# A change to a kernel

A Trainium2 kernel in Tile for eight cores. Each change is traced through the code before it is run; then its result is given, and at the end why.

## The inputs

From the reference program:

~~~python
kernel_name = 'mk_xattn_ffn_d1_seqx_r4_3c2c3c'
~~~

The reference program's inputs, by name, type and shape, before any split over the cores:

~~~text
x: bfloat16 [16, 256, 256]
ctx_1024: bfloat16 [16, 256, 256]
L0_xattn_ifgate_w: bfloat16 [16, 768]
L0_xattn_ifgate_b: bfloat16 [16]
L0_xattn_outnorm_w: bfloat16 [256]
L0_ffn_w1_w: bfloat16 [1024, 256]
L0_ffn_w1_s: bfloat16 [1024]
L0_ffn_w2_w: bfloat16 [1024, 256]
L0_ffn_w2_s: bfloat16 [1024]
L0_ffn_h1_w: bfloat16 [1024, 1024]
L0_ffn_h1_s: bfloat16 [1024]
L0_ffn_h2_w: bfloat16 [1024, 1024]
L0_ffn_h2_s: bfloat16 [1024]
L0_ffn_w3_w: bfloat16 [256, 1024]
L0_ffn_w3_s: bfloat16 [256]
~~~

## The kernel

This version passes the check below. Parts that the changes do not touch are left out, as marked.

~~~python
import ml_dtypes
import numpy as np
import concourse.bass as bass
import concourse.tile as tile
from concourse import mybir
from concourse.replica_groups import get_cc_xor_peer_info
BF = mybir.dt.bfloat16
F32 = mybir.dt.float32
I32 = mybir.dt.int32
AF = mybir.ActivationFunctionType
ALU = mybir.AluOpType
AX = mybir.AxisListType
CORES = ("core_a", "core_b", "hbm")
GROUPS = [list(range(8))]
def input_shard_spec():
    return {
        "x": (CORES, None, None),
        "ctx_1024": (CORES, None, None),
        "L0_ffn_w1_w": (CORES, None),
        "L0_ffn_w2_w": (CORES, None),
        "L0_ffn_h1_w": (CORES, None),
        "L0_ffn_h2_w": (CORES, None),
# ... lines 23 to 30 stand in the diff
    diag = (k[:, None] // 32 == (np.arange(132) // 33)[None, :]).astype(np.float32)
    sel = -((k[:, None] % 32 == np.arange(16)[None, :]) & (k[:, None] < 80)).astype(np.float32)
    return np.concatenate([sel, diag], axis=1).astype(ml_dtypes.bfloat16)
def kernel(tc, ins, outs):
    nc = tc.nc
    out = outs[0]
    x, ctx = ins["x"], ins["ctx_1024"]
    V, S, G, T = nc.vector, nc.scalar, nc.gpsimd, nc.tensor
    LN_SC = float(-0.5 * np.log(32.0))
    with (
        tc.tile_pool(name="sb", bufs=1) as sb,
        tc.tile_pool(name="wk", bufs=2) as wk,
        tc.tile_pool(name="psd", bufs=4, space=bass.MemoryType.PSUM) as psd,
        tc.tile_pool(name="psg", bufs=1, space=bass.MemoryType.PSUM) as psg,
        tc.tile_pool(name="psm", bufs=3, space=bass.MemoryType.PSUM) as psm,
    ):
        def mbank(shape, dt=F32):
            return psm.tile(shape, dt, name="mb", tag="mb")
        def dbank(shape, dt=F32):
            return psd.tile(shape, dt, name="db", tag="db")
        ctl = nc.inline_tensor(_consts(), name="ctl")
        x_sb = sb.tile([128, 4, 256], BF, name="x_sb")
        ctx_sb = sb.tile([128, 4, 256], BF, name="ctx_sb")
        cl = sb.tile([128, 148], BF, name="cl")
        gw = sb.tile([16, 768], BF, name="gw")
        gbias = sb.tile([128, 16], BF, name="gbias")
        w12n = sb.tile([128, 2, 256], BF, name="w12n")
# ... lines 58 to 84 stand in the diff
            G.affine_select(out=t[:], in_=t[:], pattern=[[step, 128]], compare_op=cmp, fill=off, base=base, channel_multiplier=mult)
            return t[:]
        ident = affine("ident", BF, 1.0, 0.0, -1, 1, 0, ALU.is_equal)
        maskn = affine("maskn", BF, 0.0, -30000.0, 1, -1, 0, ALU.is_ge)
        upper = affine("upper", F32, 1.0, 0.0, 1, -1, 0, ALU.is_ge)
        identf = affine("identf", F32, 1.0, 0.0, -1, 1, 0, ALU.is_equal)
        last = affine("last", F32, 1.0, 0.0, 0, 1, -127, ALU.is_equal)
        def const(name, shape, dt, value):
            t = sb.tile(shape, dt, name=name)
            V.memset(t[:], value)
            return t
        onesb = const("onesb", [128, 128], BF, 1.0)
        eps5 = const("eps5", [128, 1], F32, 1e-5)
        zero1 = const("zero1", [128, 1], F32, 0.0)
        mhalf = const("mhalf", [128, 8], F32, -0.5)
        neg15 = const("neg15", [128, 1], F32, -15.0)
        lnsc = const("lnsc", [128, 1], F32, LN_SC)
        onesf = const("onesf", [128, 128], F32, 1.0)
        ninf = const("ninf", [16, 256], F32, -3.0e38)
        a3 = const("a3", [128, 2, 80], BF, 0.0)
        mS = const("mS", [128, 256], BF, 0.0)
        aS = const("aS", [128, 256], BF, 0.0)
        nident = sb.tile([128, 128], BF, name="nident")
        V.tensor_scalar(out=nident[:], in0=ident, scalar1=-1.0, scalar2=None, op0=ALU.mult)
        vaug = sb.tile([128, 4, 8, 33], BF, name="vaug")
        V.memset(vaug[:, :, :, 32:33], 1.0)
        w12mine = sb.tile([128, 4, 128], BF, name="w12mine")
        h1mine = sb.tile([128, 8, 128], BF, name="h1mine")
        h2mine = sb.tile([128, 8 * 128 + 256], BF, name="h2mine")
        w12all = sb.tile([128, 8, 4, 128], BF, name="w12all")
        h1all = sb.tile([128, 8, 8, 128], BF, name="h1all")
        h2all = sb.tile([128, 8, 8 * 128 + 256], BF, name="h2all")
# ... lines 117 to 119 left out
        with (
            tc.collective(
                replica_groups=GROUPS, shared_outs=[w12all[:], h1all[:], h2all[:], stage[:]], sems=7
            ) as cc,
        ):
            sems = cc.sems
            ms = tc.manual_schedule(engines={E.PE, E.Activation, E.DVE, E.Pool})
            ms.__enter__()
            def exchange(k, dst, src, pattern):
                inc = cc.remote_dma_broadcast_einops(dst, src, remote_sem=sems[k], repeat=pattern)
                cc.wait_inc(sems[k], inc, acquire=[dst])
            order = [(0, 0), (0, 1), (1, 0), (1, 1)]
            xT = sb.tile([128, 2, 512], BF, name="xT")
            kT = sb.tile([128, 2, 512], BF, name="kT")
            gwT = sb.tile([128, 6, 16], BF, name="gwT")
            st = sb.tile([128, 4, 6], F32, name="st")
            mv = sb.tile([128, 4, 2], F32, name="mv")
# ... lines 137 to 146 stand in the diff
                remask(dps[b, i], warm)
            def remask(dp, warm=True):
                T.matmul(out=dp, lhsT=ident, rhs=maskn.unsqueeze(1).unsqueeze(1).to_broadcast([128, 2, 2, 128]), start=True, stop=warm)
            wbs = [mbank([128, 512])]
            def warm(n):
# ... lines 152 to 170 stand in the diff
            for g in range(2):
                pk = mbank([128, 512], BF) if g == 0 else dbank([128, 512], BF)
                for t in range(4):
                    T.transpose(out=pk[:, t * 128 : t * 128 + 128], in_=ctx_sb[:, t, g * 128 : g * 128 + 128], identity=ident)
                if g:
                    V.tensor_copy(out=kT[:, g, :], in_=pk[:])
                else:
                    S.copy(out=kT[:, g, :], in_=pk[:])
            S.activation(out=rs[:], in_=mv[:, :, 1], func=AF.Ln, bias=eps5[:])
            S.activation(out=rs[:], in_=rs[:], func=AF.Exp, scale=-0.5)
            gx = mbank([128, 5, 16])
            for c in range(2):
                T.matmul(out=gx[:, 4, :], lhsT=onesb[:], rhs=gwT[:, c, :], start=c == 0, stop=c == 1)
            for jb, (j, b) in enumerate(order):
                tok = (b * 2 + j) * 128
                for c in range(2):
                    T.matmul(out=gx[:, jb, :], lhsT=xT[:, c, tok : tok + 128], rhs=gwT[:, c, :], start=c == 0, stop=c == 1)
            gk = mbank([128, 4, 16])
            for jb, (j, b) in enumerate(order):
                tok = (b * 2 + j) * 128
                for n, c in enumerate((2, 4, 3, 5)):
                    T.matmul(out=gk[:, jb, :], lhsT=kT[:, c % 2, tok : tok + 128], rhs=gwT[:, c, :], start=n == 0, stop=n == 3)
            gs = sb.tile([128, 4, 16], F32, name="gs")
            pkb = sb.tile([128, 4, 16], F32, name="pkb")
            q_sb = sb.tile([128, 4, 256], BF, name="q_sb")
            def qnorm(t):
                jb = 2 * (t % 2) + t // 2
                V.tensor_scalar(out=q_sb[:, t, :], in0=x_sb[:, t, :], scalar1=mv[:, jb, 0:1], scalar2=rs[:, jb : jb + 1],
# ... lines 199 to 208 stand in the diff
            fu = sb.tile([128, 4, 8], F32, name="fu")
            S.activation(out=gs[:], in_=gs[:], func=AF.Exp, scale=2.0 / 15.0)
            S.activation(out=gs[:], in_=gs[:], func=AF.Ln, bias=1.0)
            S.activation(out=gr[:], in_=gs[:], func=AF.Exp, scale=-1.0)
            S.activation(out=fu[:], in_=gr[:, :, 8:16], func=AF.Exp, scale=30.0, bias=neg15[:])
            S.activation(out=fu[:], in_=fu[:], func=AF.Ln, bias=1.0)
            def apart(b, i, stop=False):
                for j in range(2):
                    T.matmul(out=dps[b, i][:, :, j, :], lhsT=aS[:, j * 128 : j * 128 + 128],
                             rhs=sel[:, 8 * b + i : 8 * b + i + 5 : 4, :], start=False, stop=stop and j == 1)
            def mpart(b, i, stop=False):
# ... lines 220 to 226 stand in the diff
                sl = slice(32 * i, 32 * i + 32)
                for g in range(2):
                    for j in range(2):
# ... lines 230 to 344 stand in the diff
            vws = []
            def stateweights(b):
                vw = wk.tile([128, 8, 33], BF, name="vw", tag="vw")
                G.tensor_tensor(out=vw[:], in0=vaug[:, 2 * b, :, :],
                                in1=ee[:, 8 * b : 8 * b + 8].unsqueeze(2).to_broadcast([128, 8, 33]), op=ALU.mult)
                vws.append(vw)
                G.tensor_tensor(out=qs[:, b, :].rearrange("p (h e) -> p h e", h=8), in0=q_sb[:, 2 * b + 1, :].rearrange("p (h e) -> p h e", h=8),
                                in1=ee[:, 16 + 8 * b : 24 + 8 * b].unsqueeze(2).to_broadcast([128, 8, 32]), op=ALU.mult)
            def qstrans(b):
# ... lines 354 to 376 stand in the diff
            xnT = sb.tile([128, 2, 512], BF, name="xnT")
# ... lines 378 to 396 stand in the diff
                for h in range(8):
# ... lines 398 to 413 stand in the diff
            def denom(t):
                b, j = divmod(t, 2)
                em = ee[:, 32 + 16 * j + 8 * b : 40 + 16 * j + 8 * b]
                dn = wk.tile([128, 8], F32, name="dn", tag="dn")
                V.scalar_tensor_tensor(out=dn[:], in0=num[:, t, :, 32], scalar=-1.0, in1=em, op0=ALU.mult, op1=ALU.max)
                dns[t] = dn
# ... lines 420 to 427 stand in the diff
                mss[t] = ms
            def fsum(t):
                ms = mss[t]
                f = wk.tile([128, 8], F32, name="f", tag="f")
                V.tensor_tensor(out=f[:], in0=ms[:], in1=dns[t][:], op=ALU.add)
                fs[t] = f
            def headnorm(t):
                f = fs[t]
                if t < 2:
                    S.activation(out=f[:], in_=f[:], func=AF.Ln, bias=zero1[:])
                    S.activation(out=f[:], in_=f[:], func=AF.Exp, scale=-0.5)
                else:
                    G.tensor_tensor(out=f[:], in0=f[:], in1=mhalf[:], op=ALU.pow)
            def heads(t):
                V.tensor_tensor(out=hh[:, t, :].rearrange("p (h e) -> p h e", h=8), in0=ng[:, t, :].rearrange("p (h e) -> p h e", h=8),
                                in1=fs[t][:].unsqueeze(2).to_broadcast([128, 8, 32]), op=ALU.mult)
            def addx(t):
                V.tensor_tensor(out=x1h[:, t, :], in0=hh[:, t, :], in1=x_sb[:, t, :], op=ALU.add)
            def stats(t):
                s2 = wk.tile([128, 6], F32, name="s2", tag="s2")
                V.bn_stats(out=s2[:], in_=x1h[:, t, :])
                s2s[t] = s2
            def aggr(t):
                m2 = wk.tile([128, 2], F32, name="m2", tag="m2")
                V.bn_aggr(out=m2[:], in_=s2s[t][:])
                r = wk.tile([128, 1], F32, name="r", tag="r")
                if t < 2:
                    S.activation(out=r[:], in_=m2[:, 1:2], func=AF.Ln, bias=eps5[:])
                    S.activation(out=r[:], in_=r[:], func=AF.Exp, scale=-0.5)
                else:
                    G.tensor_scalar(out=r[:], in0=m2[:, 1:2], scalar1=1e-5, scalar2=None, op0=ALU.add)
                    G.tensor_tensor(out=r[:], in0=r[:], in1=mhalf[:, 0:1], op=ALU.pow)
                m2s[t] = m2[:, 0:1]
                rss[t] = r[:]
            def residual(t0):
                heads(t0)
                addx(t0)
                heads(t0 + 1)
                stats(t0)
                addx(t0 + 1)
                aggr(t0)
                stats(t0 + 1)
                aggr(t0 + 1)
            def x1full(t):
                G.tensor_tensor(out=x1[:, t, :], in0=hh[:, t, :], in1=x_sb[:, t, :], op=ALU.add)
            pts = {}
            def xnorm(t):
                b, j = divmod(t, 2)
                V.tensor_scalar(out=xn[:, t, :], in0=x1h[:, t, :], scalar1=m2s[t],
                                scalar2=rss[t], op0=ALU.subtract, op1=ALU.mult)
                pt = mbank([128, 2, 128], BF) if t < 2 else dbank([128, 2, 128], BF)
                for g in range(2):
                    T.transpose(out=pt[:, g, :], in_=xn[:, t, g * 128 : g * 128 + 128], identity=ident)
                pts[t] = pt
            def xcopy(t):
                V.tensor_copy(out=xnT[:, :, t * 128 : t * 128 + 128], in_=pts[t][:])
            hA = sb.tile([128, 2, 8, 256], BF, name="hA")
            hB = sb.tile([128, 2, 8, 256], BF, name="hB")
            hC = sb.tile([128, 2, 8, 256], BF, name="hC")
# ... lines 487 to 525 stand in the diff
                return h2all[:, o, k * 128 : k * 128 + 128]
            def final_mm(t, z, ks):
                b, j = divmod(t, 2)
                for k in ks:
                    T.matmul(out=z[:], lhsT=hC[:, b, k, j * 128 : j * 128 + 128], rhs=h2all[:, k, 1024:1280], start=k == 0, stop=k == 7)
            def final(t, z):
                V.tensor_tensor(out=omine[:, t, :], in0=z[:], in1=x1[:, t, :], op=ALU.add)
            def hidden2_tile(j, p, split=False):
                z = dbank([128, 2, 128])
                for oi in range(2):
# ... lines 536 to 650 stand in the diff
            final_mm(2, zs[0], range(8))
            final(2, zs[0])
            hidden2_tile(1, 1)
            hidden2_tile(1, 2)
            hidden2_tile(1, 3, True)
            final_mm(3, zs[1], range(8))
            final(3, zs[1])
            ms.__exit__(None, None, None)
            for arm in tc.SwitchCoreId([E.Pool, E.SP]):
                rank = arm.logical % 8
                root = arm.logical - rank
                for t in range(4):
                    if rank:
                        peer = get_cc_xor_peer_info(arm.logical, rank, node_id_4=arm.node_id_4)
                        cc.remote_dma(stage[:, t, rank, :], omine[:, t, :], remote_sem=sems[3 + t], pid=peer.peer_pid,
                                      routing_id=peer.peer_routing_id, dma_engine_mask=peer.peer_dma_mask)
                    else:
# ... lines 668 to 674 left out
~~~

## The check

Each version is built for the chip and then run in the instruction-level simulator with its race detector on. The run must end, and the outputs must be finite and agree with the reference within bounds. A version can fail by a data race, a semaphore race, a deadlock, NaN or inf, wrong values, a read of memory that it has not written, or a refusal by the build. The simulator fills memory that was never written with NaN and refuses most reads of bytes that still belong to an earlier tile. Tile gives a tile its slot at its first write; tiles of one tag take their slots in the order in which the code first writes them, while other ready work may be reordered; a deadlock over slots is found when the kernel is built. The race detector takes semaphore waits and drains, with what follows from them, as order. Queue order serves between TensorE's matmuls and transposes, except in the row-tile case below; on another engine it does not order a compute instruction's write after an earlier compute instruction's read, whatever the distance. It also counts as data races, when nothing orders them, two engines on one PSUM bank and 32-partition quadrant, reads included; two matmuls from different row tiles of one tiling mode into one bank and quadrant; and two Pool instructions in which different Q7 cores both read or both write the same 16 partitions, the cores being counted from each operand's start partition. A wait on an engine's compute instruction covers its earlier compute instructions. Most reads of SBUF or PSUM bytes last written under another tensor's name are refused, padding included.

## Change 1, to the kernel above

~~~diff
--- before.py
+++ after.py
@@ -23,8 +23,6 @@
         "L0_ffn_w3_w": (None, CORES),
         "L0_ffn_w1_s": (CORES,),
         "L0_ffn_w2_s": (CORES,),
-        "L0_ffn_h1_s": (CORES,),
-        "L0_ffn_h2_s": (CORES,),
     }
 def _consts():
     k = np.arange(128)
@@ -58,27 +56,29 @@
         h1n = sb.tile([128, 1024], BF, name="h1n")
         h2n = sb.tile([128, 1024], BF, name="h2n")
         w3n = sb.tile([128, 2, 128], BF, name="w3n")
-        scb = sb.tile([128, 6], BF, name="scb")
+        scb = sb.tile([128, 4], BF, name="scb")
+        hs = sb.tile([16, 128], BF, name="hs")
         onw = sb.tile([128, 256], BF, name="onw")
         S.preload_act_table_set("natural_log_exp_and_others")
-        for b in range(2):
-            nc.sync.dma_start(out=x_sb[:, 2 * b : 2 * b + 2, :], in_=x[b].rearrange("(j p) d -> p j d", p=128))
+        nc.sync.dma_start(out=x_sb[:], in_=x.rearrange("b (j p) d -> p (b j) d", p=128))
         nc.sync.dma_start(out=gw[:], in_=ins["L0_xattn_ifgate_w"][:, :])
         nc.sync.dma_start(out=ctx_sb[:], in_=ctx.rearrange("b (j p) d -> p (b j) d", p=128))
         nc.sync.dma_start(out=cl[:], in_=ctl[:])
         nc.sync.dma_start(out=gbias[:], in_=ins["L0_xattn_ifgate_b"][None, :].to_broadcast([128, 16]))
         nc.sync.dma_start(out=w12n[:, 0, :], in_=ins["L0_ffn_w1_w"][:, :])
         nc.sync.dma_start(out=w12n[:, 1, :], in_=ins["L0_ffn_w2_w"][:, :])
-        for i, n in enumerate(("h1", "w1", "w2", "h2")):
+        for i, n in enumerate(("w1", "w2")):
             nc.sync.dma_start(out=scb[:, i : i + 1], in_=ins[f"L0_ffn_{n}_s"].rearrange("(p a) -> p a", a=1))
-            if i == 0:
-                nc.sync.dma_start(out=h1n[:], in_=ins["L0_ffn_h1_w"][:, :])
-        nc.sync.dma_start(out=scb[:, 4:6], in_=ins["L0_ffn_w3_s"].rearrange("(a p) -> p a", p=128))
+        nc.sync.dma_start(out=h1n[:], in_=ins["L0_ffn_h1_w"][:, :])
+        for i, n in enumerate(("h1", "h2")):
+            nc.sync.dma_start(out=hs[8 * i : 8 * i + 8, :], in_=ins[f"L0_ffn_{n}_s"].rearrange("(o p) -> o p", p=128))
+        nc.sync.dma_start(out=scb[:, 2:4], in_=ins["L0_ffn_w3_s"].rearrange("(a p) -> p a", p=128))
         nc.sync.dma_start(out=h2n[:], in_=ins["L0_ffn_h2_w"][:, :])
         nc.sync.dma_start(out=w3n[:], in_=ins["L0_ffn_w3_w"].rearrange("(a p) k -> p a k", p=128))
         nc.sync.dma_start(out=onw[:], in_=ins["L0_xattn_outnorm_w"][None, :].to_broadcast([128, 256]))
         diag = cl[:, 16:148]
-        sc = sb.tile([128, 6], F32, name="sc")
+        sc = sb.tile([128, 4], F32, name="sc")
+        hsT = sb.tile([128, 16], F32, name="hsT")
         def affine(name, dt, on, off, step, mult, base, cmp):
             t = sb.tile([128, 128], dt, name=name)
             G.memset(t[:], on)
@@ -137,10 +137,8 @@
             rs = sb.tile([128, 4], F32, name="rs")
             sel = sb.tile([128, 16, 128], BF, name="sel")
             G.tensor_copy(out=sel[:], in_=cl[:, 0:16].unsqueeze(2).to_broadcast([128, 16, 128]))
-            G.tensor_copy(out=sc[:, 0:1], in_=scb[:, 0:1])
-            G.tensor_scalar(out=h1n[:], in0=h1n[:], scalar1=sc[:, 0:1], scalar2=None, op0=ALU.mult)
+            G.tensor_copy(out=sc[:, 0:2], in_=scb[:, 0:2])
             G.tensor_copy(out=vaug[:, :, :, 0:32], in_=ctx_sb[:].rearrange("p t (h e) -> p t h e", h=8))
-            G.tensor_copy(out=sc[:, 3:6], in_=scb[:, 3:6])
             dps = {}
             def mask(b, i, warm=False):
                 dps[b, i] = dbank([128, 2, 2, 128])[:]
@@ -152,19 +150,16 @@
                 for _ in range(n):
                     T.matmul(out=wbs[-1][:], lhsT=onesb[:], rhs=onesb[:].unsqueeze(1).to_broadcast([128, 4, 128]), start=True, stop=True)
             warm(5)
-            pxs = [mbank([128, 512], BF), mbank([128, 512], BF)]
-            for b in range(2):
-                for g in range(2):
-                    for t in (2 * b, 2 * b + 1):
-                        T.transpose(out=pxs[g][:, t * 128 : t * 128 + 128], in_=x_sb[:, t, g * 128 : g * 128 + 128], identity=ident)
             for g in range(2):
-                S.copy(out=xT[:, g, :], in_=pxs[g][:])
+                px = mbank([128, 512], BF)
+                for t in range(4):
+                    T.transpose(out=px[:, t * 128 : t * 128 + 128], in_=x_sb[:, t, g * 128 : g * 128 + 128], identity=ident)
+                S.copy(out=xT[:, g, :], in_=px[:])
             pg = psg.tile([128, 6, 16], BF, name="pg", tag="gb")
             for c in range(6):
                 T.transpose(out=pg[:, c, :], in_=gw[:, c * 128 : c * 128 + 128], identity=ident[0:16, 0:16])
-            for b in range(2):
-                for j in range(2):
-                    V.bn_stats(out=st[:, 2 * j + b, :], in_=x_sb[:, 2 * b + j, :])
+            for jb, (j, b) in enumerate(order):
+                V.bn_stats(out=st[:, jb, :], in_=x_sb[:, 2 * b + j, :])
             V.tensor_copy(out=gwT[:], in_=pg[:])
             for jb in range(4):
                 V.bn_aggr(out=mv[:, jb, :], in_=st[:, jb, :])
@@ -199,10 +194,10 @@
                                 op0=ALU.subtract, op1=ALU.mult)
             V.tensor_tensor(out=gs[:], in0=gx[:, 4:5, :].to_broadcast([128, 4, 16]),
                             in1=mv[:, :, 0:1].to_broadcast([128, 4, 16]), op=ALU.mult)
+            qnorm(0)
             V.tensor_tensor(out=gs[:], in0=gx[:, 0:4, :], in1=gs[:], op=ALU.subtract)
             V.tensor_tensor(out=pkb[:], in0=gk[:], in1=gbias[:].unsqueeze(1).to_broadcast([128, 4, 16]), op=ALU.add)
             V.tensor_tensor(out=gs[:], in0=gs[:], in1=rs[:].unsqueeze(2).to_broadcast([128, 4, 16]), op=ALU.mult)
-            qnorm(0)
             V.tensor_tensor(out=gs[:], in0=gs[:], in1=pkb[:], op=ALU.add)
             qnorm(1)
             gr = sb.tile([128, 4, 16], F32, name="gr")
@@ -220,7 +215,6 @@
                 for g in range(2):
                     T.matmul(out=dps[b, i][:, g, :, :], lhsT=sel[:, 8 * b + 4 * g + i, :], rhs=mS[:], start=False, stop=stop and g == 1)
             Ss = sb.tile([128, 4, 512], BF, name="Ss")
-            S1 = sb.tile([128, 512], BF, name="S1")
             s1 = {}
             def scores(b, i):
                 sp = dbank([128, 2, 2, 128]) if b else mbank([128, 2, 2, 128])
@@ -230,115 +224,109 @@
                         tok = (2 * b + j) * 128
                         T.matmul(out=sp[:, g, j, :], lhsT=kT[sl, g, tok : tok + 128], rhs=qT[sl, g, tok : tok + 128],
                                  start=True, stop=True)
-                if b:
-                    s1[i] = sp
-                return sp[:].rearrange("p g j t -> p (g j t)")
-            def qtrans(b, pq):
+                s1[b, i] = sp[:].rearrange("p g j t -> p (g j t)")
+            def qtrans(b):
+                pq = mbank([128, 2, 256], BF)
                 for j in range(2):
                     for g in range(2):
                         T.transpose(out=pq[:, g, j * 128 : j * 128 + 128], in_=q_sb[:, 2 * b + j, g * 128 : g * 128 + 128], identity=ident)
+                return pq
             qT = sb.tile([128, 2, 512], BF, name="qT")
             mask(0, 0)
             mask(0, 1)
             mask(0, 2, True)
-            pq = mbank([128, 2, 256], BF)
-            qtrans(0, pq)
+            pq = qtrans(0)
             remask(dps[0, 2])
             remask(dps[0, 2])
             V.tensor_copy(out=qT[:, :, 0:256], in_=pq[:])
-            for i in range(3):
-                S.copy(out=Ss[:, i, :], in_=scores(0, i))
+            scores(0, 0)
+            S.copy(out=Ss[:, 0, :], in_=s1[0, 0])
+            scores(0, 1)
+            S.copy(out=Ss[:, 1, :], in_=s1[0, 1])
+            scores(0, 2)
+            S.copy(out=Ss[:, 2, :], in_=s1[0, 2])
             qnorm(2)
             qnorm(3)
-            V.tensor_copy(out=sc[:, 1:3], in_=scb[:, 1:3])
             for m in range(2):
-                V.tensor_scalar(out=w12n[:, m, :], in0=w12n[:, m, :], scalar1=sc[:, 1 + m : 2 + m], scalar2=None, op0=ALU.mult)
+                V.tensor_scalar(out=w12n[:, m, :], in0=w12n[:, m, :], scalar1=sc[:, m : 1 + m], scalar2=None, op0=ALU.mult)
             gb = psg.tile([128, 512], F32, name="gb", tag="gb")
             lp, a0, aT = gb[:, 0:32], gb[:, 64:80], gb[0:16, 128:384]
             fuf = fu[:].rearrange("p a h -> p (a h)")
             T.matmul(out=lp, lhsT=upper, rhs=fuf, start=True, stop=False)
             T.matmul(out=lp[:, 16:32], lhsT=onesf[:], rhs=fuf[:, 0:16], start=False, stop=True)
             aa = sb.tile([128, 32], F32, name="aa")
+            aaj = aa[:].rearrange("p (j h) -> p j h", j=2)
+            ar = sb.tile([128, 2, 16], F32, name="ar")
+            V.scalar_tensor_tensor(out=a3[:, :, 0:16].rearrange("p j (b h) -> p j b h", b=2),
+                                   in0=gr[:, :, 0:8].rearrange("p (j b) h -> p j b h", b=2), scalar=-30.0,
+                                   in1=lp.rearrange("p (j b h) -> p j b h", j=2, b=2), op0=ALU.mult, op1=ALU.add)
             V.scalar_tensor_tensor(out=aa[:].rearrange("p (a h) -> p a h", h=8), in0=gr[:, :, 0:8], scalar=-30.0,
                                    in1=lp.rearrange("p (a h) -> p a h", h=8), op0=ALU.mult, op1=ALU.add)
-            aaj = aa[:].rearrange("p (j h) -> p j h", j=2)
-            ar = sb.tile([128, 2, 16], F32, name="ar")
-            for j in range(2):
-                V.scalar_tensor_tensor(out=a3[:, j, 0:16].rearrange("p (b h) -> p b h", b=2), in0=gr[:, 2 * j : 2 * j + 2, 0:8], scalar=-30.0,
-                                       in1=lp[:, 16 * j : 16 * j + 16].rearrange("p (b h) -> p b h", b=2), op0=ALU.mult, op1=ALU.add)
             V.tensor_tensor(out=ar[:], in0=aaj, in1=a3[:, :, 0:16], op=ALU.subtract)
             V.tensor_copy(out=a3[:, :, 32:48], in_=ar[:])
             V.tensor_tensor(out=a3[:, :, 64:80], in0=ar[:], in1=a3[:, :, 32:48], op=ALU.subtract)
-            pwh = dbank([128, 8, 128], BF)
-            for k in range(8):
-                T.transpose(out=pwh[:, k, :], in_=h1n[:, k * 128 : k * 128 + 128], identity=ident)
+            remask(dps[0, 2])
             for j in range(2):
                 T.transpose(out=aT[:, j * 128 : j * 128 + 128], in_=aa[:, 16 * j : 16 * j + 16], identity=identf)
-            pa = mbank([80, 2, 128])
-            pw = mbank([128, 8, 128], BF)
+            V.tensor_tensor_scan(out=mS[0:16, :], data0=aT, data1=ninf[:], initial=-3.0e38, op0=ALU.max, op1=ALU.max)
+            pw = mbank([128, 4, 128], BF)
             for m in range(2):
                 for k in range(2):
                     T.transpose(out=pw[:, 2 * m + k, :], in_=w12n[:, m, k * 128 : k * 128 + 128], identity=ident)
+            pa = mbank([80, 2, 128])
             for j in range(2):
                 T.matmul(out=pa[:, j, :], lhsT=a3[:, j, :], rhs=nident[:], start=True, stop=True)
+            scores(0, 3)
+            remask(dps[0, 2], False)
             S.copy(out=aS[0:80, :], in_=pa[:].rearrange("p j t -> p (j t)"))
-            V.tensor_tensor_scan(out=mS[0:16, :], data0=aT, data1=ninf[:], initial=-3.0e38, op0=ALU.max, op1=ALU.max)
-            pq = pw[:, 4:8, :].rearrange("p (g j) t -> p g (j t)", g=2)
-            qtrans(1, pq)
-            S.copy(out=w12mine[:], in_=pw[:, 0:4, :])
+            S.copy(out=w12mine[:], in_=pw[:])
             exchange(0, w12all[:], w12mine[:], "R p k f -> S p R k f")
-            V.tensor_copy(out=qT[:, :, 256:512], in_=pq)
-            remask(dps[0, 2], False)
+            V.tensor_copy(out=Ss[:, 3, :], in_=s1[0, 3])
+            G.tensor_copy(out=sc[:, 2:4], in_=scb[:, 2:4])
+            for a in range(2):
+                G.tensor_scalar(out=w3n[:, a, :], in0=w3n[:, a, :], scalar1=sc[:, 2 + a : 3 + a], scalar2=None, op0=ALU.mult)
             Ds, Ps = {}, {}
             def decay(b, i):
                 dd = wk.tile([128, 512], BF, name="dd", tag=f"dd{i}")
                 S.activation(out=dd[:], in_=dps[b, i].rearrange("p g j t -> p (g j t)"), func=AF.Exp, bias=lnsc[:])
                 Ds[b, i] = dd
             def weigh(b, i):
-                if b and not i:
-                    src = S1[:]
-                elif b:
-                    src = s1[i][:].rearrange("p g j t -> p (g j t)")
-                else:
-                    src = Ss[:, i, :]
+                src = s1[b, i] if b else Ss[:, i, :]
                 pp = wk.tile([128, 2, 2, 128], BF, name="pp", tag=f"pp{i}")
                 V.tensor_tensor(out=pp[:].rearrange("p g j t -> p (g j t)"), in0=src, in1=Ds[b, i][:], op=ALU.mult)
                 Ps[b, i] = pp
-            sp3 = scores(0, 3)
             mpart(0, 0)
-            pm = mbank([128, 2, 16], BF)
+            apart(0, 0, True)
+            decay(0, 0)
+            pm = mbank([128, 3, 16], BF)
             for j in range(2):
                 T.transpose(out=pm[:, j, :], in_=mS[0:16, j * 128 : j * 128 + 128], identity=ident[0:16, 0:16])
-            apart(0, 0, True)
-            decay(0, 0)
+            T.transpose(out=pm[:, 2, :], in_=hs[:], identity=ident[0:16, 0:16])
             mT = sb.tile([128, 32], F32, name="mT")
-            V.tensor_copy(out=mT[:].rearrange("p (j h) -> p j h", j=2), in_=pm[:])
-            V.tensor_copy(out=h1mine[:], in_=pwh[:])
-            exchange(1, h1all[:], h1mine[:], "R p k f -> S p R k f")
+            V.tensor_copy(out=mT[:].rearrange("p (j h) -> p j h", j=2), in_=pm[:, 0:2, :])
             mpart(0, 1)
             apart(0, 1, True)
             decay(0, 1)
             T.matmul(out=a0, lhsT=last, rhs=mT[:, 0:16], start=True, stop=True)
-            V.tensor_copy(out=Ss[:, 3, :], in_=sp3)
             ee = sb.tile([128, 64], F32, name="ee")
             V.tensor_tensor(out=ee[:, 0:16], in0=aa[:, 0:16], in1=a0, op=ALU.subtract)
             V.scalar_tensor_tensor(out=ee[:, 16:32], in0=a0, scalar=LN_SC, in1=mT[:, 16:32], op0=ALU.add, op1=ALU.subtract)
             V.scalar_tensor_tensor(out=ee[:, 32:64], in0=lp, scalar=-15.0, in1=mT[:], op0=ALU.add, op1=ALU.subtract)
             S.activation(out=ee[:], in_=ee[:], func=AF.Exp)
+            V.tensor_copy(out=hsT[:], in_=pm[:, 2, :])
             mpart(0, 2)
             apart(0, 2, True)
             decay(0, 2)
-            weigh(0, 0)
-            weigh(0, 1)
-            weigh(0, 2)
             mask(0, 3)
             mpart(0, 3)
             apart(0, 3, True)
             decay(0, 3)
-            mask(1, 0)
-            mpart(1, 0)
-            apart(1, 0, True)
-            decay(1, 0)
+            weigh(0, 0)
+            weigh(0, 1)
+            weigh(0, 2)
+            pwh = dbank([128, 8, 128], BF)
+            for k in range(8):
+                T.transpose(out=pwh[:, k, :], in_=h1n[:, k * 128 : k * 128 + 128], identity=ident)
             gain = sb.tile([128, 256], BF, name="gain")
             qs = sb.tile([128, 2, 256], BF, name="qs")
             qsT = sb.tile([128, 2, 2, 128], BF, name="qsT")
@@ -354,23 +342,13 @@
                 pq = mbank([128, 2, 128], BF)
                 for g in range(2):
                     T.transpose(out=pq[:, g, :], in_=qs[:, b, g * 128 : g * 128 + 128], identity=ident)
-                V.tensor_copy(out=qsT[:, b], in_=pq[:])
+                S.copy(out=qsT[:, b], in_=pq[:])
             stateweights(0)
-            G.tensor_scalar(out=gain[:], in0=onw[:], scalar1=1.0, scalar2=None, op0=ALU.add)
-            stateweights(1)
-            pws = {}
             def h2_transposes():
                 pw = psg.tile([128, 8, 128], BF, name="ph2", tag="gb")
                 for k in range(8):
                     T.transpose(out=pw[:, k, :], in_=h2n[:, k * 128 : k * 128 + 128], identity=ident)
-                pws[2] = pw
-            def h2_send():
-                S.copy(out=h2mine[:, 0:1024], in_=pws[2][:].rearrange("p k f -> p (k f)"))
-                pw = mbank([128, 256], BF)
-                for k in range(2):
-                    T.transpose(out=pw[:, k * 128 : k * 128 + 128], in_=w3n[:, k, :], identity=ident)
-                S.copy(out=h2mine[:, 1024:1280], in_=pw[:])
-                exchange(2, h2all[:], h2mine[:], "R p f -> S p R f")
+                return pw
             x1 = sb.tile([128, 4, 256], F32, name="x1")
             x1h = sb.tile([128, 4, 256], BF, name="x1h")
             xn = sb.tile([128, 4, 256], BF, name="xn")
@@ -378,19 +356,18 @@
             num = sb.tile([128, 4, 8, 33], BF, name="num")
             hh = sb.tile([128, 4, 256], BF, name="hh")
             ng = sb.tile([128, 4, 256], BF, name="ng")
-            mss = {}
-            cbds, opb, sqs, dns, fs, s2s, m2s, rss = {}, {}, {}, {}, {}, {}, {}, {}
-            def state(b):
-                cp = mbank([128, 2, 132])
+            mss, cbds, opb, sqs, dns, fs, s2s, m2s, rss = {}, {}, {}, {}, {}, {}, {}, {}, {}
+            def state(b, bank):
+                cp = bank([128, 2, 132])
                 for g in range(2):
                     T.matmul(out=cp[:, g, :], lhsT=ctx_sb[:, 2 * b, g * 128 : g * 128 + 128],
                              rhs=vws[b][:, 4 * g : 4 * g + 4, :].rearrange("p h e -> p (h e)"), start=True, stop=True)
                 cbd = wk.tile([128, 2, 132], BF, name="cbd", tag="cbd")
                 V.tensor_tensor(out=cbd[:], in0=cp[:], in1=diag.unsqueeze(1).to_broadcast([128, 2, 132]), op=ALU.mult)
                 cbds[b] = cbd
-            def pv(t):
+            def pv(t, bank):
                 b, j = divmod(t, 2)
-                op = mbank([128, 8, 33])
+                op = bank([128, 8, 33])
                 if j:
                     for g in range(2):
                         T.matmul(out=op[:, 4 * g : 4 * g + 4, :], lhsT=qsT[:, b, g, :], rhs=cbds[b][:, g, :], start=g == 0, stop=False)
@@ -398,16 +375,11 @@
                     g, i = h // 4, h % 4
                     T.matmul(out=op[:, h, :], lhsT=Ps[b, i][:, g, j, :], rhs=vaug[:, t, h, :], start=j == 0, stop=j == 0 or h == 7)
                 opb[t] = op
-            def square(t):
+            def numer(t):
                 sq = wk.tile([128, 8, 32], F32, name="sq", tag="sq")
-                S.activation(out=sq[:], in_=num[:, t, :, 0:32], func=AF.Square, scale=float(32.0**-0.5))
+                S.activation(out=sq[:], in_=opb[t][:, :, 0:32], func=AF.Square, scale=float(32.0**-0.5))
+                S.copy(out=num[:, t], in_=opb[t][:])
                 sqs[t] = sq
-            def numer(t):
-                if t % 2:
-                    V.tensor_copy(out=num[:, t], in_=opb[t][:])
-                else:
-                    S.copy(out=num[:, t], in_=opb[t][:])
-                square(t)
             def gained(t):
                 G.tensor_tensor(out=ng[:, t, :].rearrange("p (h e) -> p h e", h=8), in0=num[:, t, :, 0:32],
                                 in1=gain[:].rearrange("p (h e) -> p h e", h=8), op=ALU.mult)
@@ -420,8 +392,9 @@
             def denom2(t):
                 dn = dns[t]
                 V.tensor_tensor(out=dn[:], in0=dn[:], in1=num[:, t, :, 32], op=ALU.max)
-                G.tensor_scalar(out=dn[:], in0=dn[:], scalar1=5e-5, scalar2=1e-3, op0=ALU.add, op1=ALU.mult)
-                G.tensor_tensor(out=dn[:], in0=dn[:], in1=dn[:], op=ALU.mult)
+                eng = V if t < 1 else G
+                eng.tensor_scalar(out=dn[:], in0=dn[:], scalar1=5e-5, scalar2=1e-3, op0=ALU.add, op1=ALU.mult)
+                eng.tensor_tensor(out=dn[:], in0=dn[:], in1=dn[:], op=ALU.mult)
             def meansq(t):
                 ms = wk.tile([128, 8], F32, name="ms", tag="ms")
                 V.tensor_reduce(out=ms[:], in_=sqs[t][:], axis=AX.X, op=ALU.add)
@@ -487,39 +460,25 @@
             def gbank(shape, dt=F32):
                 return psg.tile(shape, dt, name="zg", tag="gb")
             zz, sgs = {}, {}
-            def layer1(b, p, b1, b2):
-                layer1_mm(b, p, b1, b2)
-                layer1_act(b, p)
-            def layer1_mm(b, p, b1, b2):
-                z1, z2 = b1([128, 2, 256]), b2([128, 2, 256])
+            def layer1(b, j, hf, b1, b2):
+                z1, z2 = b1([128, 4, 128]), b2([128, 4, 128])
+                tok = 256 * b + 128 * j
                 for m, z in ((0, z1), (1, z2)):
-                    for oi in range(2):
+                    for oi in range(4):
                         for k in range(2):
-                            T.matmul(out=z[:, oi, :], lhsT=w12all[:, 2 * p + oi, 2 * m + k, :],
-                                     rhs=xnT[:, k, 256 * b : 256 * b + 256], start=k == 0, stop=k == 1)
-                zz[b, p] = z1, z2
-            def layer1_act(b, p):
-                silu(b, p)
-                glu(b, p)
-            def silu(b, p):
-                z1, z2 = zz[b, p]
-                sg = wk.tile([128, 2, 256], BF, name="sg", tag=f"sg{p}")
+                            T.matmul(out=z[:, oi, :], lhsT=w12all[:, 4 * hf + oi, 2 * m + k, :],
+                                     rhs=xnT[:, k, tok : tok + 128], start=k == 0, stop=k == 1)
+                sg = wk.tile([128, 4, 128], BF, name="sg", tag=f"sg{hf}")
                 S.activation(out=sg[:], in_=z1[:], func=AF.Silu)
-                sgs[b, p] = sg
-            def glu(b, p):
-                z1, z2 = zz[b, p]
-                sg = sgs[b, p]
-                V.tensor_tensor(out=hA[:, b, 2 * p : 2 * p + 2, :], in0=z2[:], in1=sg[:], op=ALU.mult)
-            def hidden_mm(src, wt, b, p, bank, between=None):
-                z = bank([128, 2, 256])
+                V.tensor_tensor(out=hA[:, b, 4 * hf : 4 * hf + 4, j * 128 : j * 128 + 128], in0=z2[:], in1=sg[:], op=ALU.mult)
+            def hidden_mm(src, wt, b, p, z, ks=range(8), sl=slice(0, 256)):
                 for oi in range(2):
-                    for k in range(8):
-                        T.matmul(out=z[:, oi, :], lhsT=wt(2 * p + oi, k), rhs=src[:, b, k, :], start=k == 0, stop=k == 7)
-                    if between and oi == 0:
-                        between()
-                return z
-            def gelu(dst, z, b, p):
-                S.activation(out=dst[:, b, 2 * p : 2 * p + 2, :], in_=z[:], func=AF.Gelu)
+                    for k in ks:
+                        T.matmul(out=z[:, oi, sl], lhsT=wt(2 * p + oi, k), rhs=src[:, b, k, sl], start=k == 0, stop=k == 7)
+            def gelu(layer, dst, z, b, p, sl=slice(0, 256), ois=range(2), zsl=None):
+                for oi in ois:
+                    o = 2 * p + oi
+                    S.activation(out=dst[:, b, o, sl], in_=z[:, oi, zsl or sl], func=AF.Gelu, scale=hsT[:, 8 * layer + o : 8 * layer + o + 1])
             def wt1(o, k):
                 return h1all[:, o, k, :]
             def wt2(o, k):
@@ -536,115 +495,139 @@
                     for k in range(8):
                         T.matmul(out=z[:, oi, :], lhsT=wt2(2 * p + oi, k), rhs=hB[:, 1, k, j * 128 : j * 128 + 128], start=k == 0, stop=k == 7)
                     if split:
-                        S.activation(out=hC[:, 1, 2 * p + oi, j * 128 : j * 128 + 128], in_=z[:, oi, :], func=AF.Gelu)
+                        gelu(1, hC, z, 1, p, TS[j], (oi,), slice(0, 128))
                         if oi == 0:
                             z = dbank([128, 2, 128])
                 if not split:
-                    S.activation(out=hC[:, 1, 2 * p : 2 * p + 2, j * 128 : j * 128 + 128], in_=z[:], func=AF.Gelu)
-            state(0)
+                    gelu(1, hC, z, 1, p, TS[j], range(2), slice(0, 128))
+            TS = (slice(0, 128), slice(128, 256))
+            G.tensor_scalar(out=gain[:], in0=onw[:], scalar1=1.0, scalar2=None, op0=ALU.add)
+            state(0, mbank)
             weigh(0, 3)
-            mask(1, 1)
-            mpart(1, 1)
-            apart(1, 1, True)
-            decay(1, 1)
+            mask(1, 0)
             qstrans(0)
-            pv(0)
-            pv(1)
+            pv(0, mbank)
+            V.tensor_copy(out=h1mine[:], in_=pwh[:])
+            pv(1, mbank)
             numer(0)
             numer(1)
+            exchange(1, h1all[:], h1mine[:], "R p k f -> S p R k f")
+            meansq(0)
+            denom(0)
+            denom2(0)
             gained(0)
-            denom(0)
+            fsum(0)
+            headnorm(0)
             denom(1)
-            denom2(0)
             denom2(1)
             gained(1)
-            meansq(0)
-            fsum(0)
-            headnorm(0)
             meansq(1)
             fsum(1)
             headnorm(1)
-            S.copy(out=S1[:], in_=scores(1, 0))
-            scores(1, 1)
-            for i in (2, 3):
+            mpart(1, 0)
+            apart(1, 0, True)
+            ph2 = h2_transposes()
+            pq = qtrans(1)
+            pw3 = mbank([128, 256], BF)
+            for k in range(2):
+                T.transpose(out=pw3[:, k * 128 : k * 128 + 128], in_=w3n[:, k, :], identity=ident)
+            for i in range(1, 4):
                 mask(1, i)
                 mpart(1, i)
                 apart(1, i, True)
+            S.copy(out=h2mine[:, 1024:1280], in_=pw3[:])
+            wbs.append(mbank([128, 512]))
+            warm(4)
+            stateweights(1)
+            residual(0)
+            silu0 = wk.tile([128, 1], F32, name="tiny", tag="tiny")
+            S.activation(out=silu0[:], in_=zero1[:], func=AF.Silu)
+            xnorm(0)
+            xcopy(0)
+            xnorm(1)
+            xcopy(1)
+            V.tensor_copy(out=h2mine[:, 0:1024], in_=ph2[:].rearrange("p k f -> p (k f)"))
+            exchange(2, h2all[:], h2mine[:], "R p f -> S p R f")
+            V.tensor_copy(out=qT[:, :, 256:512], in_=pq[:])
+            layer1(0, 0, 0, mbank, mbank)
+            layer1(0, 0, 1, mbank, gbank)
+            layer1(0, 1, 0, mbank, mbank)
+            layer1(0, 1, 1, mbank, gbank)
+            x1full(0)
+            x1full(1)
+            S.preload_act_table_set("natural_log_exp_and_others")
+            za = [mbank([128, 2, 256]), mbank([128, 2, 256])]
+            for i in range(4):
                 decay(1, i)
-            wbs.append(mbank([128, 512]))
-            warm(8)
-            residual(0)
-            for a in range(4):
-                G.tensor_scalar(out=h2n[:, 256 * a : 256 * a + 256], in0=h2n[:, 256 * a : 256 * a + 256], scalar1=sc[:, 3:4], scalar2=None, op0=ALU.mult)
-            for a in range(2):
-                G.tensor_scalar(out=w3n[:, a, :], in0=w3n[:, a, :], scalar1=sc[:, 4 + a : 5 + a], scalar2=None, op0=ALU.mult)
-            tiny = wk.tile([128, 1], F32, name="tiny", tag="tiny")
-            S.activation(out=tiny[:], in_=zero1[:], func=AF.Silu)
+            gelu0 = wk.tile([128, 1], F32, name="tiny", tag="tiny")
+            S.activation(out=gelu0[:], in_=zero1[:], func=AF.Gelu)
+            hidden_mm(hA, wt1, 0, 0, za[0], sl=TS[0])
+            hidden_mm(hA, wt1, 0, 1, za[1], sl=TS[0])
+            scores(1, 0)
+            weigh(1, 0)
+            scores(1, 1)
+            weigh(1, 1)
+            hidden_mm(hA, wt1, 0, 0, za[0], sl=TS[1])
             scores(1, 2)
-            xnorm(0)
-            weigh(1, 0)
-            xnorm(1)
-            xcopy(0)
-            xcopy(1)
-            weigh(1, 1)
+            weigh(1, 2)
             scores(1, 3)
-            weigh(1, 2)
             weigh(1, 3)
-            state(1)
-            layer1(0, 0, dbank, dbank)
-            layer1(0, 1, mbank, mbank)
+            hidden_mm(hA, wt1, 0, 1, za[1], sl=TS[1])
+            state(1, dbank)
             qstrans(1)
-            pv(2)
+            za.append(mbank([128, 2, 256]))
+            hidden_mm(hA, wt1, 0, 2, za[2])
+            pv(2, dbank)
+            pv(3, dbank)
             numer(2)
-            denom(2)
-            layer1_mm(0, 2, dbank, dbank)
-            silu(0, 2)
-            pv(3)
-            denom2(2)
-            gained(2)
             numer(3)
-            meansq(2)
-            fsum(2)
-            layer1_mm(0, 3, dbank, dbank)
-            headnorm(2)
-            glu(0, 2)
-            denom(3)
-            meansq(3)
-            denom2(3)
-            layer1_act(0, 3)
-            fsum(3)
-            headnorm(3)
-            gained(3)
-            h2_transposes()
-            h2_send()
-            za = [mbank([128, 2, 256]), mbank([128, 2, 256])]
+            for p in range(2):
+                gelu(0, hB, za[p], 0, p)
+            za.append(gbank([128, 2, 256]))
+            hidden_mm(hA, wt1, 0, 3, za[3])
+            gelu(0, hB, za[2], 0, 2)
+            gelu(0, hB, za[3], 0, 3)
+            for t in (2, 3):
+                denom(t)
+                meansq(t)
+                denom2(t)
+                fsum(t)
+                headnorm(t)
+                gained(t)
+            residual(2)
+            x1full(2)
+            x1full(3)
+            zb = [mbank([128, 2, 256]), mbank([128, 2, 256])]
             for oi in range(2):
                 for ks in (range(6), range(6, 8)):
                     for p in range(2):
                         for k in ks:
-                            T.matmul(out=za[p][:, oi, :], lhsT=wt1(2 * p + oi, k), rhs=hA[:, 0, k, :], start=k == 0, stop=k == 7)
-            residual(2)
-            for t in range(4):
-                x1full(t)
-            za.append(hidden_mm(hA, wt1, 0, 2, gbank))
-            xnorm(2)
-            za.append(hidden_mm(hA, wt1, 0, 3, mbank, lambda: xnorm(3)))
-            xcopy(2)
-            xcopy(3)
-            for p in range(4):
-                layer1(1, p, dbank, dbank)
-            for p in range(4):
-                gelu(hB, za[p], 0, p)
-            for p in range(4):
-                gelu(hB, hidden_mm(hA, wt1, 1, p, dbank), 1, p)
-            for p in range(4):
-                gelu(hC, hidden_mm(hB, wt2, 0, p, dbank), 0, p)
-            hidden2_tile(0, 0)
+                            T.matmul(out=zb[p][:, oi, :], lhsT=wt2(2 * p + oi, k), rhs=hB[:, 0, k, :], start=k == 0, stop=k == 7)
+            gelu(1, hC, zb[0], 0, 0)
+            gelu(1, hC, zb[1], 0, 1)
+            for p in (2, 3):
+                z = mbank([128, 2, 256])
+                hidden_mm(hB, wt2, 0, p, z)
+                gelu(1, hC, z, 0, p)
+                xnorm(p)
+                xcopy(p)
+            for j in range(2):
+                for hf in range(2):
+                    layer1(1, j, hf, dbank, dbank)
             zs = [mbank([128, 256]), mbank([128, 256])]
             for t in range(2):
                 final_mm(t, zs[t], range(8))
                 final(t, zs[t])
-            for p in range(1, 4):
+            for p in range(4):
+                z = dbank([128, 2, 256])
+                if p < 3:
+                    hidden_mm(hA, wt1, 1, p, z)
+                    gelu(0, hB, z, 1, p)
+                else:
+                    for j in range(2):
+                        hidden_mm(hA, wt1, 1, p, z, sl=TS[j])
+                        gelu(0, hB, z, 1, p, TS[j])
+            for p in range(4):
                 hidden2_tile(0, p)
             hidden2_tile(1, 0)
             zs = [mbank([128, 256]), mbank([128, 256])]
~~~

### Trace

1. The hunks, in order.
 - Shard spec: `h1_s` and `h2_s` leave it.
 - Loads: `scb` shrinks to 4 columns, new `hs` [16,128], one DMA for `x`, new `sc` [128,4] and `hsT` [128,16].
 - Pool prologue: the scaling of `h1n` goes.
 - `px` becomes a loop. `bn_stats` is reordered.
 - `qnorm(0)` moves up.
 - Scores: `scores` stores APs in `s1[b, i]`, `S1` goes, `qtrans` allocates its own bank. The `a3` write becomes one 4-D instruction, `pw` holds 4 blocks, and `pm` gets a third block for `hs`.
 - `state`, `pv` and `numer` take banks or read PSUM directly. `denom2(0)` moves to Vector.
 - `layer1` works on 128 tokens and 4 output blocks. `gelu` takes a pointer scale.
 - The tail is reordered over tags `mb` (3 slots), `db` (4) and `gb` (1).

2. Are the scales the right bytes? `L0_ffn_w3_s` is absent from the spec and is viewed whole as "(a p) -> p a" into two columns, so an unlisted input is whole. `h1_s` is then 1024 long and "(o p) -> o p" gives 8 rows of 128, into `hs[0:8]`; `h2_s` fills `hs[8:16]`. All 16 rows are written before `T.transpose(out=pm[:, 2, :], in_=hs[:], ...)`. The output is [128,16] bf16, unit step, even run, 4-byte start (offset 64 bytes), so the skill's pair rule for 2-byte transposes holds. `hsT[p, o]` is the h1 scale of channel 128·o+p, and `hsT[p, 8+o]` that of h2.

3. Does a scale on the output equal the old scale on the weight? The old code multiplied row p of `h1n` (output channel) before the transpose. Now z[p] of block o holds the unscaled sum, and `scale=hsT[:, 8 * layer + o : ...]` multiplies before Gelu. Is block o of the gathered weight the natural block o? `wt2(o, k)` contracts natural columns k of h2 with `hB[:, b, k]`, which came from `h1all[:, k]`, so the gathered index is natural. Layer indices: `gelu(0, hB, ...)` follows `wt1`, `gelu(1, hC, ...)` follows `wt2`, in every call including both branches of `hidden2_tile`. The skill's ScalarE page allows a [128,1] pointer scale; `hsT` is fp32.

4. `sc` columns: w1→0, w2→1, w3→2:4. `G.tensor_copy(out=sc[:, 0:2])` precedes `scalar1=sc[:, m : 1 + m]`. `sc[:, 2:4]` is written before the `w3n` scaling, which precedes the `pw3` transposes. No old column 4 or 5 remains.

5. The `x` load: b step 65536 and j step 32768 with j=2 merge into one step of 32768. Index b·2+j matches `2 * b + j` in `bn_stats`; rows `jb` = 2j+b match `order`.

6. The 4-D `a3` write: out steps j 80, b 8, h 1; `gr` steps j 32, b 16, h 1; `lp` 16, 8, 1. Old per-j code read `gr[2j+b]` and `lp[16j+8b+h]`: the same elements. Is it encodable? Three free dims plus partitions; the skill names three 3-D patterns for the two-tensor layout and says the partition count is carried apart from the step pairs. It likely fits, though scalar_tensor_tensor is not named there. Only one input is PSUM.

7. Tag `mb`, in write order. `wbs[0]`, px, px, pk, gx, gk, pq, three scores: each old tile's last reader is written before the slot is needed. Then pw, pa, scores(0,3) are three live tiles; `aS`, `w12mine` and `Ss[:, 3, :]` copies drain them, and none waits for pm. pm ends at the `hsT` copy. Then cp, qs transposes, pv(0), pv(1): `numer` of both is written before `qtrans(1)`. pq stays live across pw3, `wbs[1]`, xnorm(0), xnorm(1), so at most two others are needed at once; it ends with the `qT[:, :, 256:512]` copy before `layer1`.

8. Next in `mb`: `layer1(0,0,0)` takes two, `(0,0,1)` one plus `gb`, and so on, each drained by Silu and the multiply. `za[0]`, `za[1]` hold two; `qstrans(1)` takes the third and frees it with `S.copy` before `za.append(mbank(...))`. The zb pair needs `gelu` on za[0] and za[1], already written. z for p=2 uses za[2]'s slot and p=3 uses zb[0]'s. No cycle.

9. Tag `gb`: pg, gb, ph2, z2, z2, za[3]. The last read of gb is `ee[:, 32:64]`, before `h2_transposes()`; ph2 ends at the `h2mine[:, 0:1024]` copy, before the first `gbank`. Closed.

10. Tag `db`: pk, m00, m01, m02 fill four; m03 takes pk's; pwh follows decay(0,0); mask(1,0) follows decay(0,1). masks (1,1..3) need decay(0,2), decay(0,3) and the `h1mine` copy, all written before. Then scores(1,0..3) need decay(1,i), written above them. Could weigh(1,i) hold state(1)? It is written straight after its scores and needs only `Ds` and `s1`. pv(2), pv(3), the xnorm banks and the late layer-1 pairs follow drained tiles.

11. Accumulation bits. In `za[0]`, `sl=TS[0]` runs oi 0 then 1, each group ending at k=7; the later `TS[1]` start clears bits of the bank but, by the skill's PSUM page, not data. No first-half group adds afterwards. zb interleaves two different banks; within a bank oi 0 finishes before oi 1 starts. `remask(dps[0, 2], False)` restarts that bank before `mpart(0, 2)`, and nothing restarts it later.

12. Bank conflicts: p=3 of the second batch reads z `TS[0]` on Scalar while PE goes on to `TS[1]` of the same bank. It is one tile, and Tile orders same-bank accesses of two engines within a tensor. Row tiles: one `scores(b, i)` uses partitions 32i only, in its own bank, and slot changes pass through a reader on another engine. The 16-row transposes into pm share row tile 0.

13. Other data. `weigh(0, 3)` reads `Ss[:, 3, :]`, copied earlier; `weigh(1, i)` reads one PSUM input. `gained(0)` follows the `gain` write. `layer1(0, 0, *)` needs `xnT` 0:128 from xcopy(0). The first `hidden_mm` with `TS[0]` needs `hA[:, 0, 0:8, 0:128]`, filled by hf 0 and 1. `numer` reads the bank twice on Scalar, then `num` serves `denom`.

14. The wk tags with two slots: sq, ms, dn, f have two live (t=0,1) and are consumed by `residual(0)` before t=2; m2 and r are used by xnorm(0), xnorm(1) before aggr(2). pp and dd have one per b. Fine. `h2mine` is written in both parts before `exchange(2)`.

15. No fault stands. The riskiest new access is the pointer scale `hsT`, closed by `V.tensor_copy(out=hsT[:], in_=pm[:, 2, :])` ahead of every `gelu`; a smaller doubt is the 4-D operand of step 6. The forecast is a pass.

Verdict before the run: it passes the check (chance of passing: 82 in 100).

### Result

The version passed the check.

## Why change 1 passed

A near version read memory that it had not written, or went out of bounds:

~~~text
concourse.bass_interp.WorkerFailure: Worker process crashed during simulation: 1 (exit code 1), 2 (exit code 1), 3 (exit code 1), 4 (exit code 1), 5 (exit code 1), 6 (exit code 1), 7 (exit code 1), 8 (exit code 1)
Worker 1 raised RuntimeError: Attempt to read data for psum tensor gb_337 (id: 16) accessed memory that's uninitialized
(The other workers' errors are in this exception's `raised`, and on stderr.)
~~~

From that version to this one:

~~~diff
--- before.py
+++ after.py
@@ -266,8 +266,8 @@
             V.tensor_copy(out=a3[:, :, 32:48], in_=ar[:])
             V.tensor_tensor(out=a3[:, :, 64:80], in0=ar[:], in1=a3[:, :, 32:48], op=ALU.subtract)
-            V.tensor_tensor_scan(out=mS[0:16, :], data0=aT, data1=ninf[:], initial=-3.0e38, op0=ALU.max, op1=ALU.max)
             remask(dps[0, 2])
             for j in range(2):
                 T.transpose(out=aT[:, j * 128 : j * 128 + 128], in_=aa[:, 16 * j : 16 * j + 16], identity=identf)
+            V.tensor_tensor_scan(out=mS[0:16, :], data0=aT, data1=ninf[:], initial=-3.0e38, op0=ALU.max, op1=ALU.max)
             pw = mbank([128, 4, 128], BF)
             for m in range(2):
@@ -599,7 +599,7 @@
             x1full(3)
             zb = [mbank([128, 2, 256]), mbank([128, 2, 256])]
-            for ks in (range(6), range(6, 8)):
-                for p in range(2):
-                    for oi in range(2):
+            for oi in range(2):
+                for ks in (range(6), range(6, 8)):
+                    for p in range(2):
                         for k in ks:
                             T.matmul(out=zb[p][:, oi, :], lhsT=wt2(2 * p + oi, k), rhs=hB[:, 0, k, :], start=k == 0, stop=k == 7)
~~~

The easiest place to break it was the moved scan. `tensor_tensor_scan(out=mS[0:16, :], data0=aT, ...)` reads `aT`, which is `gb[0:16, 128:384]`, and only the two `T.transpose(out=aT[...], in_=aa[...], identity=identf)` calls write those columns. Here the scan is written after them, so Tile makes it wait for both.

In the near version the scan stood before `remask(dps[0, 2])` and before those transposes. Tile takes dependencies from the order in which the code writes accesses, so the read had no earlier writer to wait for. The matmuls into `lp` fill only `gb[:, 0:32]`. The message, "psum tensor gb_337 ... uninitialized", names the tile; it prints no instruction, but the scan is the only reader of unwritten `gb` columns.

The crash hid a second fault, not run. The near version placed `oi` inside `ks`: in `zb[p]`, `oi` 1's `start` at k=0 fell between k=5 and k=6 of `oi` 0. By the PSUM page, `first_mm` clears the bank's bits, so k=6 would overwrite six summed terms. This version's outer `for oi in range(2)` finishes each group first. On a chip, by the skill page and the code, the scan would take whatever those columns last held and `zb` would lose six terms; not run there.

The trace in hindsight. The forecast was right. Step 11 did the most: "within a bank oi 0 finishes before oi 1 starts" is exactly what keeps `zb` sound. The trace never placed the moved scan against the two `aT` transposes; step 9 followed the slots of `gb` and its last read, not the first write of each column. So the place the near version failed at was left open. The doubt in step 6 over the 4-D `a3` operand is settled for the build and the simulator, not for a chip.

To carry over. When a read of a PSUM tile shared by several slices is moved, check that the very columns it reads are written earlier in the code. When matmul loops over one bank are reordered, check that no other group's `start` falls inside an open group.
